# A change to a kernel

A Trainium2 kernel in raw Bass. Each change is traced through the code before it is run; then its result is given, and at the end why.

## The inputs

The reference program's inputs, by name, type and shape:

~~~text
L0_attn_x: float32 [4, 512, 128]
L0_attn_emb_weight: float32 [32, 16]
L0_attn_qkv_w: float32 [3072, 128]
L0_attn_o_w: float32 [128, 1024]
L0_ffn_router_w: float32 [160, 128]
L0_ffn_expert_bias: float32 [160]
L0_ffn_w_gate: float32 [160, 64, 128]
L0_ffn_w_down: float32 [160, 128, 64]
L0_ffn_w_gate_shared: float32 [64, 128]
L0_ffn_w_down_shared: float32 [128, 64]
L0_c: float32 [4, 128]
L0_wmod: float32 [128, 768]
~~~

## The kernel

This version passes the check below. Parts that the changes do not touch are left out, as marked.

~~~python
import math
from contextlib import ExitStack
import numpy as np
import concourse.bass as bass
from concourse import mybir
from concourse.alu_op_type import AluOpType as ALU
F32 = mybir.dt.float32
F32R = mybir.dt.float32r
ACT = mybir.ActivationFunctionType
AX = mybir.AxisListType
P = 128
B, S, D = 4, 512, 128
H, HD = 16, 64
NBUCKET, MAXDIST = 32, 128
E, I, TOPK = 160, 64, 8
ROUTED = 2.5
LN_EPS, SUM_EPS = 1e-5, 1e-9
T = B * S
QT = S // P
NT = T // P
HPAIRS = H // 2
UNITS = 2 * QT
EPAIRS = E // 2
STRIP = 2 * S - P
QKV = 3 * H * HD
HIGH, LOW = 0, 1
PASSES = ((HIGH, HIGH), (HIGH, LOW), (LOW, HIGH))
BANK_PROJ, BANK_S, BANK_T, BANK_O, BANK_Y = 0, 2, 4, 6, 7
BANK_ACC, BANK_G = 0, 4
DEPTH = 4
HALF = T // 2
ROUND = 2 * DEPTH
LAG = 3
def adaln_block(nc, x, emb, qkv_t, o_t, router_t, expert_bias, gate_t_in, down_t, gate_shared_t,
                down_shared_t, c_t, wmod, bucket_onehot, identity, out):
    G = HPAIRS * UNITS
    PAIR_STACKED = 8 * 16
    STACKED = PAIR_STACKED * HPAIRS // 2
    bias_rows = nc.dram_tensor("bias_rows", [H, 2 * S], F32, kind="Internal").ap()
    comb_rows = nc.dram_tensor("comb_rows", [EPAIRS, 2, T], F32, kind="Internal").ap()
    ctx = ExitStack()
    with ctx:
        def sb(name, shape, dt=F32):
            return ctx.enter_context(nc.sbuf_tensor(name, shape, dt))
        def sem(name):
            return ctx.enter_context(nc.semaphore(name))
        ps = ctx.enter_context(nc.psum_tensor("ps", [P, 8, 512], F32))
        ident = sb("ident", [P, P])
        x_all = sb("x_all", [P, B, QT * D])
        wT = sb("wT", [P, 2, QKV], F32R)
        woT = sb("woT", [P, HPAIRS, D])
        hT = sb("hT", [P, B, 2, S], F32R)
        hcur = sb("hcur", [P, 2, S], F32R)
        strips = sb("strips", [P, H * STRIP])
        PT = sb("PT", [P, 2, 2 * QT * S])
        work = PT[:, :, :].rearrange("p a n -> p (a n)")
        qk = sb("qk", [P, 4, S], F32R)
        qkL = qk[:, 0:2, :]
        qkH = qk[:, 2:4, :]
        stack = sb("stack", [P, 2, 2, 2, S], F32R)
        k_low = sb("k_low", [P, 2, S], F32R)
        kLow = (k_low[:, :, :], hT[:, 0, :, :])
        v_sb = sb("v_sb", [P, 2, QT, 4 * HD])
        prob = sb("prob", [P, UNITS, S])
        oT = sb("oT", [P, 2, S])
        yT = sb("yT", [P, S])
        nmax = sb("nmax", [P, UNITS])
        rsum = sb("rsum", [P, UNITS])
        rinv = sb("rinv", [P, UNITS])
        modT = sb("modT", [P, 6, B])
        gate_t = sb("gate_t", [P, 2, B])
        cT = sb("cT", [P, B])
        cS = sb("cS", [P, B])
        stats = sb("stats", [P, NT, 6])
        mv = sb("mv", [P, NT, 2])
        std = sb("std", [P, NT])
        rstd = sb("rstd", [P, NT])
        routerT = sb("routerT", [P, E])
        wgsT = sb("wgsT", [P, I])
        wdsT = sb("wdsT", [I, D])
        ebias = sb("ebias", [P, 2])
        values = v_sb[:, :, :, :].rearrange("p a t n -> p (a t n)")
        onehot = work[0:NBUCKET, 0:2 * S]
        row_sb = work[0:H, 2 * S:4 * S]
        xn = work[:, 2048:4096].rearrange("p (n d) -> p n d", d=D)
        qkv_in = work[:, 4096:4096 + QKV]
        h_full = (prob[:, 0, :], work[:, 4096 + QKV:4096 + QKV + S], work[:, 4096 + QKV + S:8192],
                  prob[:, UNITS - 1, :])
        wmod_sb = strips[:, 0:6 * D]
        emb_sb = strips[0:NBUCKET, 6 * D:6 * D + H]
        strip3 = strips[:, :].rearrange("p (h n) -> p h n", h=H)
        h2 = work[:, 0:2048].rearrange("p (c s) -> p c s", c=B)
        xn2 = work[:, 2048:4096].rearrange("p (n d) -> p n d", d=D)
        top8 = work[:, 6656:6784].rearrange("p (n k) -> p n k", k=TOPK)
        tsum = sb("tsum", [P, 2, NT])
        comb = strips[:, 0:NT * E].rearrange("p (n e) -> p n e", e=E)
        probsT = strips[:, NT * E:NT * E + T]
        probsT2 = strips[0:E - P, NT * E + T:NT * E + 2 * T]
        cb = strips[:, 0:DEPTH * T].rearrange("p (r t) -> p r t", r=DEPTH)
        combT = strips[:, 8192:8192 + T]
        combT2 = strips[0:E - P, 10240:10240 + T]
        w_in = strips[:, 12288:12288 + DEPTH * 2 * P].rearrange("p (r n) -> p r n", r=DEPTH)
        wT_flat = wT[:, :, :].rearrange("p a n -> p (a n)")
        w_parts = wT_flat[:, 0:DEPTH * 4 * P].rearrange("p (r m n) -> p r m n", r=DEPTH, m=2)
        silu = values.rearrange("p (a n) -> p a n", a=2)
        weighted = work[:, 0:4 * HALF].rearrange("p (a n) -> p a n", n=HALF)
        h_high = stack[:, :, :, :, :].rearrange("p a b c s -> p (a b c s)").rearrange("p (a n) -> p a n", n=HALF)
        h_low = wT_flat[:, 2 * HALF:6 * HALF].rearrange("p (a n) -> p a n", n=HALF)
        hw = prob[:, 0:B, :]
        ld = {n: sem("ld_" + n) for n in ("ident", "c", "wmod", "emb", "onehot", "x0", "x", "qkv0", "qkv1", "ow",
                                          "small", "row", "strips0", "strips1", "strips2", "strips3", "strips4", "hcur")}
        sil_done, mod_mm = sem("sil_done"), sem("mod_mm")
        row_mm, row_out = sem("row_mm"), sem("row_out")
        grp_mm, grp_high, grp_used = sem("grp_mm"), sem("grp_high"), sem("grp_used")
        var_done, std_done, xn_done, full_done = sem("var_done"), sem("std_done"), sem("xn_done"), sem("full_done")
        dve_step, s_stats = sem("dve_step"), sem("new_stats")
        w_high, w_split = sem("w_high"), sem("w_split")
        s_qk, s_qkh, s_qkl = sem("qk_projected"), sem("qk_high"), sem("qk_low")
        s_stack = [sem("stack_even"), sem("stack_odd")]
        s_s, s_ttr, s_exp, s_t = sem("scores"), sem("biased"), sem("exped"), sem("transposed")
        s_ca, s_cd = sem("copied_by_act"), sem("copied_by_dve")
        s_v, s_vc, s_pv = sem("v_projected"), sem("v_copied"), sem("pv_done")
        s_rinv, s_prob, s_o = sem("sums_inverted"), sem("normalised"), sem("o_copied")
        s_ymm, s_yg, s_ytr, s_x2 = sem("y_added"), sem("y_gated"), sem("y_transposed"), sem("x_updated")
        s_comb_late, s_first_rows = sem("combine_late"), sem("first_rows_loaded")
        s_back, s_kept = sem("probs_transposed"), sem("top_kept")
        s_lg, s_sig, s_comb, s_ctr, s_cev, s_cst = (sem("logits"), sem("sigmoid"), sem("combine"),
                                                    sem("comb_transposed"), sem("comb_copied"), sem("comb_stored"))
        s_sg, s_ss, s_sd = sem("shared_gate"), sem("shared_silu"), sem("shared_down")
        s_wi = [sem(f"weights_loaded{r}") for r in range(DEPTH)]
        s_cb = [sem(f"rows_loaded{r}") for r in range(DEPTH)]
        s_wh, s_w = sem("weights_high"), sem("weights_split")
        s_g, s_silu, s_mul, s_d = sem("gated"), sem("silu_done"), sem("weighted"), sem("down_done")
        s_hh, s_hl = sem("weighted_high"), sem("weighted_low")
        s_z, s_ztr, s_fin, s_out = sem("z_done"), sem("z_transposed"), sem("final"), sem("stored")
        QKV_STEPS = (0, 2, 4, 1, 3, 5)
        FIRST_ORDER = (0, 3, 1, 2)
        FIRST_BANKS = (BANK_S, BANK_O, BANK_Y, BANK_T + 1)
        STRIP_PARTS = (0, 2, 4, 8, 12)
        X2_AHEAD = 1
        def copied(b, g):
            return (s_ca if g % 2 == 0 else s_cd), b * (G // 2) + (g // 2 + 1)
        def copy_unit(copy, n, u):
            head, qt = divmod(u, QT)
            dst = PT[:, n % 2, head * QT * S:(head + 1) * QT * S].rearrange("p (k s) -> p k s", s=S)
            return copy(dst[:, :, qt * P:(qt + 1) * P],
                        ps[:, BANK_T + u % 2, :].rearrange("p (k s) -> p k s", s=P))
        LOGITS = (BANK_PROJ, BANK_S, BANK_PROJ, BANK_S)
        PROBS = (BANK_O, BANK_T, BANK_O, BANK_T)
        COMBS = (BANK_S, BANK_S, BANK_O, BANK_T)
        apart = sem("apart")
        block = ctx.enter_context(nc.Block())
        @block.sync
        def _(sp):
            def load_x(batches, name):
                sp.dma_start(x_all[:, batches, :].rearrange("p b (t d) -> p b t d", d=D),
                             x[batches].rearrange("b (t p) d -> p b t d", p=P)).then_inc(ld[name], 16)
            def load_qkv(part):
                sp.dma_start(qkv_in.rearrange("p (n c) -> p n c", n=3)[:, :, part * 512:(part + 1) * 512],
                             qkv_t.rearrange("p (n c) -> p n c", n=3)[:, :, part * 512:(part + 1) * 512]
                             ).then_inc(ld[f"qkv{part}"], 16)
            load_x(slice(0, 1), "x0")
            sp.dma_start(emb_sb, emb).then_inc(ld["emb"], 16)
            sp.dma_start(onehot, bucket_onehot).then_inc(ld["onehot"], 16)
            sp.dma_start(cT[:, :], c_t).then_inc(ld["c"], 16)
            sp.dma_start(wmod_sb, wmod).then_inc(ld["wmod"], 16)
            sp.dma_start(ident[:, :], identity).then_inc(ld["ident"], 16)
            load_qkv(0)
            load_x(slice(1, B), "x")
            sp.wait_ge(row_out, 2)
            sp.dma_start(bias_rows, row_sb).then_inc(ld["row"], 16)
            sp.wait_ge(ld["row"], 16)
            sp.wait_ge(mod_mm, 1)
            def load_strips(k):
                first, end = (STRIP_PARTS + (H,))[k:k + 2]
                src = bass.AP(bias_rows.tensor, first * 2 * S, [[1, P], [2 * S, end - first], [1, STRIP]])
                sp.dma_start(strip3[:, first:end, :], src).then_inc(ld[f"strips{k}"], 16)
            load_strips(0)
            load_qkv(1)
            def stack_pair(b, n):
                par = n % 2
                if n >= 2:
                    sp.wait_ge(s_s, b * G + UNITS * (n - 1))
                    sp.sem_inc(apart, 1)
                projected = b * HPAIRS + (n + 1)
                halves = ((0, slice(0, HD), slice(HD, P)), (1, slice(HD, P), slice(0, HD)))
                sp.wait_ge(s_qkh, projected)
                sp.sem_inc(apart, 1)
                for head, own, _ in halves:
                    sp.dma_start(stack[own, par, head, :, :].bitcast(F32),
                                 qkH[own, :, :].bitcast(F32)).then_inc(s_stack[par], 16)
                sp.wait_ge(s_qkl, projected)
                sp.sem_inc(apart, 1)
                for head, own, other in halves:
                    sp.dma_start(stack[other, par, head, :, :].bitcast(F32),
                                 qk[own, 0:4:3, :].bitcast(F32)).then_inc(s_stack[par], 16)
                    sp.dma_start(kLow[par][own, head, :].bitcast(F32),
                                 qkL[own, 1, :].bitcast(F32)).then_inc(s_stack[par], 16)
                    sp.dma_start(kLow[par][other, head, :].bitcast(F32),
                                 qkL[own, 1, :].bitcast(F32)).then_inc(s_stack[par], 16)
            stack_pair(0, 0)
            load_strips(1)
            sp.dma_start(woT[:, :, :], o_t.rearrange("(n p) d -> p n d", p=P)).then_inc(ld["ow"], 16)
            stack_pair(0, 1)
            load_strips(2)
            load_strips(3)
            stack_pair(0, 2)
            load_strips(4)
            stack_pair(0, 3)
            sp.dma_start(routerT[:, :], router_t).then_inc(ld["small"], 16)
            sp.dma_start(wgsT[:, :], gate_shared_t).then_inc(ld["small"], 16)
            sp.dma_start(wdsT[:, :], down_shared_t).then_inc(ld["small"], 16)
            sp.dma_start(ebias[:, 0:1], expert_bias[0:P, :]).then_inc(ld["small"], 16)
            sp.dma_start(ebias[0:E - P, 1:2], expert_bias[P:E, :]).then_inc(ld["small"], 16)
            for b in range(B - 1):
                for n in range(2, HPAIRS + 2):
                    if n == HPAIRS - 2:
                        sp.wait_ge(s_v, b * HPAIRS + HPAIRS)
                        sp.sem_inc(apart, 1)
                        sp.dma_start(hcur[:, :, :].bitcast(F32), hT[:, bass.ds(b + 1, 1), :, :].rearrange(
                            "p o l s -> p (o l) s").bitcast(F32)).then_inc(ld["hcur"], 16)
                    stack_pair(b, n + 2)
            for n in range(2, HPAIRS - 2):
                stack_pair(B - 1, n + 2)
            def load_weights(i, r):
                at = i * (DEPTH * P) + r * P
                sp.dma_start(w_in[:, r, 0:P], gate_t_in[:, bass.ds(at, P)]).then_inc(s_wi[r], 16)
                sp.dma_start(w_in[:, r, P:2 * P], down_t[bass.ds(at, P), :]).then_inc(s_wi[r], 16)
            def load_rows(i, r, tokens=slice(0, T), loaded=None):
                for half in range(2):
                    row = comb_rows[bass.ds(i * DEPTH + r, 1), half, tokens]
                    sp.dma_start(cb[half * I:(half + 1) * I, r, tokens], row.broadcast_to(
                        [I, tokens.stop - tokens.start])).then_inc(loaded or s_cb[r], 16)
            sp.wait_ge(s_ttr, B * G)
            for r in range(DEPTH):
                load_weights(0, r)
            flat = comb_rows.rearrange("n two t -> (n two) t")
            for b in range(B):
                sp.wait_ge(s_cev, 2 * (b + 1))
                sp.dma_start(flat[0:P, b * S:(b + 1) * S], combT[:, b * S:(b + 1) * S]).then_inc(s_cst, 16)
                sp.dma_start(flat[P:E, b * S:(b + 1) * S], combT2[:, b * S:(b + 1) * S]).then_inc(s_cst, 16)
                if b == 1:
                    sp.wait_ge(s_cst, 64)
                    load_rows(0, 0, slice(0, HALF), s_first_rows)
            sp.wait_ge(s_cst, 32 * B)
            load_rows(0, 0, slice(HALF, T))
            for r in range(1, DEPTH):
                load_rows(0, r)
            with sp.Fori(0, EPAIRS // DEPTH - 1) as i:
                for r in range(DEPTH):
                    sp.wait_ge(s_w, i * DEPTH + (r + 1))
                    sp.sem_inc(apart, 1)
                    load_weights(i + 1, r)
                    sp.wait_ge(s_mul, i * ROUND + 2 * (r + 1))
                    sp.sem_inc(apart, 1)
                    load_rows(i + 1, r)
            for b in range(B):
# ... lines 258 to 262 left out
        def _(pe):
# ... lines 264 to 275 left out
            def transpose_first(b):
                pe.wait_ge(xn_done, b + 1)
                for t in range(QT):
                    last = nc.tensor.transpose(ps[:, FIRST_BANKS[b], t * P:(t + 1) * P], xn[:, QT * b + t, :],
                                               ident[:, :])
                last.then_inc(grp_mm, 1)
# ... lines 282 to 295 left out
            def project_v(b, i):
                half, hp = i % 2, 2 * (i // 2) % HPAIRS
                pe.wait_ge(s_qkl, b * HPAIRS + max(i + 1, 2))
                for t in (2 * half, 2 * half + 1):
                    for k, (a, m) in enumerate(PASSES):
                        last = nc.tensor.matmul(
                            ps[:, BANK_PROJ + half, (t % 2) * 256:(t % 2 + 1) * 256],
                            hcur[:, a, t * P:(t + 1) * P],
                            wT[:, m, 2 * H * HD + hp * P:2 * H * HD + (hp + 2) * P],
                            start=k == 0, stop=k == 2)
                last.then_inc(s_v, 1)
            def scores(b, n, u):
                head, qt = divmod(u, QT)
                par, g = n % 2, n * UNITS + u
                if u == 0:
                    pe.wait_ge(s_stack[par], b * STACKED + PAIR_STACKED * (n // 2 + 1))
                if g >= 2:
                    pe.wait_ge(s_ttr, b * G + (g - 1))
                nc.tensor.matmul(ps[:, BANK_S + g % 2, :], stack[:, par, head, 0, qt * P:(qt + 1) * P],
                                 stack[:, par, head, 1, :], start=True, stop=False)
                nc.tensor.matmul(ps[:, BANK_S + g % 2, :], stack[:, par, head, 0, qt * P:(qt + 1) * P],
                                 kLow[par][:, head, :], start=False, stop=True).then_inc(s_s, 1)
            def transpose_probs(b, n, u):
                g = UNITS * n + u
                pe.wait_ge(s_prob, b * G + (g + 1))
                if g >= 2:
                    pe.wait_ge(*copied(b, g - 2))
                for kb in range(QT):
                    last = nc.tensor.transpose(ps[:, BANK_T + u % 2, kb * P:(kb + 1) * P],
                                               prob[:, u, kb * P:(kb + 1) * P], ident[:, :])
                last.then_inc(s_t, 1)
            def attend(b, n, kb):
                if kb == 0:
                    for unit in (UNITS - 2, UNITS - 1):
                        pe.wait_ge(*copied(b, UNITS * n + unit))
                    pe.wait_ge(s_vc, b * HPAIRS + (2 * (n // 2) + 2))
                    if n >= 1:
# ... lines 333 to 341 left out
            def project_out(b, n):
                hp = n % HPAIRS
                pe.wait_ge(s_o, b * HPAIRS + (n + 1))
                if hp == 0:
                    pe.wait_ge(s_x2, b + (n // HPAIRS + X2_AHEAD))
                nc.tensor.matmul(ps[:, BANK_Y, :], woT[:, hp, :], oT[:, n % 2, :], start=hp == 0,
                                 stop=hp == HPAIRS - 1, skip_group_check=True).then_inc(s_ymm, 1)
            def transpose_y(b):
                pe.wait_ge(s_yg, b + 1)
                for t in range(QT):
                    last = nc.tensor.transpose(ps[:, BANK_Y, t * P:(t + 1) * P], yT[:, t * P:(t + 1) * P], ident[:, :])
                last.then_inc(s_ytr, 1)
# ... lines 354 to 417 left out
            def transpose_normed(b):
                pe.wait_ge(xn_done, B + b + 1)
                for t in range(QT):
                    last = nc.tensor.transpose(ps[:, BANK_S + b, t * P:(t + 1) * P], xn2[:, QT * b + t, :], ident[:, :])
                last.then_inc(grp_mm, 1)
            def logits(b):
                pe.wait_ge(full_done, B + max(b, 1) + 1)
                if b >= 2:
                    pe.wait_ge(s_sig, 2 * (b - 1))
                nc.tensor.matmul(ps[:, LOGITS[b], :], routerT[:, 0:P], h2[:, b, :], start=True,
                                 stop=True).then_inc(s_lg, 1)
                nc.tensor.matmul(ps[0:E - P, LOGITS[b] + 1, :], routerT[:, P:E], h2[:, b, :], start=True,
                                 stop=True).then_inc(s_lg, 1)
            def transpose_sigmoids(b):
                pe.wait_ge(s_sig, 2 * (b + 1))
                if b >= 2:
                    pe.wait_ge(s_kept, b - 1)
                if b == 1:
                    pe.wait_ge(full_done, 2 * B)
                for t in range(QT):
                    at = ps[:, PROBS[b] + t // 2, (t % 2) * E:(t % 2 + 1) * E]
                    n = b * S + t * P
                    nc.tensor.transpose(at[:, 0:P], probsT[:, n:n + P], ident[:, :])
                    last = nc.tensor.transpose(at[:, P:E], probsT2[:, n:n + P], ident[0:E - P, 0:E - P])
                last.then_inc(s_back, 1)
# ... lines 443 to 471 left out
            def shared_gate(b):
                pe.wait_ge(s_sig, 2 * (2 + (b >= 2) + 1))
                nc.tensor.matmul(ps[0:I, BANK_ACC + b, :], wgsT[:, :], h2[:, b, :], start=True,
                                 stop=True).then_inc(s_sg, 1)
# ... lines 476 to 480 left out
            def shared_down(b):
                pe.wait_ge(s_ss, b + 1)
                return nc.tensor.matmul(ps[:, BANK_ACC + b, :], wdsT[:, :], hw[0:I, b, :], start=True, stop=False,
                                        skip_group_check=True)
# ... lines 485 to 493 left out
            def product(bank, weights, rows, start, stop):
                for k, (a, m) in enumerate(PASSES):
                    for c in range(2):
                        last = nc.tensor.matmul(ps[:, bank + c, :], weights(a), rows(m, c), start=start and k == 0,
                                                stop=stop and k == 2, skip_group_check=True)
                return last
            def gate(i, k):
                r, half = divmod(k, 2)
                return product(BANK_G + 2 * half, lambda a: w_parts[:, r, a, 0:P],
                               lambda m, c: hT[:, 2 * half + c, m, :], True, True)
            def down(k, stop):
                k = k % ROUND
                r, half = divmod(k, 2)
                ring = (h_high, h_low)
                return product(BANK_ACC + 2 * half, lambda a: w_parts[:, r, a, P:2 * P],
                               lambda m, c: ring[m][:, k % 4, c * S:(c + 1) * S], False, stop)
            def round_of(i, first):
                for k in range(ROUND):
                    r, half = divmod(k, 2)
                    if half == 0:
                        pe.wait_ge(s_w, i * DEPTH + (r + 1))
                    if not (first and k < 2):
                        pe.wait_ge(s_silu, i * ROUND + (k - 1))
                    gate(i, k).then_inc(s_g, 1)
                    if not (first and k < LAG):
                        pe.wait_ge(s_hl, i * ROUND + (k + 1 - LAG))
                        down(k - LAG, False).then_inc(s_d, 1)
# ... lines 521 to 538 left out
        def _(act):
            act.wait_ge(ld["c"], 16)
            nc.scalar.activation(cS[:, :], cT[:, :], ACT.Silu).then_inc(sil_done, 1)
            def deviation(tiles, count):
                act.wait_ge(var_done, count)
                nc.scalar.activation(std[:, tiles], mv[:, tiles, 1], ACT.Sqrt).then_inc(std_done, 1)
            def qkv_high(part):
                act.wait_ge(ld[f"qkv{part}"], 16)
                for k in QKV_STEPS[3 * part:3 * part + 3]:
                    nc.scalar.mul(wT[:, HIGH, k * 512:(k + 1) * 512], qkv_in[:, k * 512:(k + 1) * 512],
                                  HD ** -0.5 if k < 2 else 1.0).then_inc(w_high, 1)
            def first_high(n):
                b = FIRST_ORDER[n]
                act.wait_ge(full_done, n + 1)
                nc.scalar.copy(hcur[:, HIGH, :] if b == 0 else hT[:, b, HIGH, :], h_full[b]).then_inc(grp_high, 1)
# ... lines 554 to 559 left out
            def qk_high(b, n):
                act.wait_ge(s_qk, b * HPAIRS + (n + 1))
                if n >= 1:
                    act.wait_ge(s_stack[(n - 1) % 2], b * STACKED + PAIR_STACKED * ((n - 1) // 2 + 1))
                nc.scalar.copy(qkH[:, :, :], ps[:, BANK_PROJ:BANK_PROJ + 2, :]).then_inc(s_qkh, 1)
            def exponential(b, n, u):
                act.wait_ge(s_ttr, b * G + (UNITS * n + u + 1))
                nc.scalar.activation(prob[:, u, :], prob[:, u, :], ACT.Exp, bias=nmax[:, u:u + 1],
                                     scale=-1.0, accum_out=rsum[:, u:u + 1]).then_inc(s_exp, 1)
            def copy_probs(b, n, u):
                act.wait_ge(s_t, b * G + (UNITS * n + u + 1))
                if u == 0 and n >= 2:
                    act.wait_ge(s_pv, b * HPAIRS + (n - 1))
                copy_unit(nc.scalar.copy, n, u).then_inc(s_ca, 1)
            def copy_v(b, i):
                act.wait_ge(s_v, b * HPAIRS + (i + 1))
                half = i % 2
                nc.scalar.copy(v_sb[:, (i // 2) % 2, 2 * half:2 * half + 2, :].rearrange("p t n -> p (t n)"),
                               ps[:, BANK_PROJ + half, :]).then_inc(s_vc, 1)
            def pair(b, n, final=False):
                exponential(b, n, 0)
                exponential(b, n, 1)
                if n == 0:
                    qk_high(b, 1)
                if n >= 1:
                    copy_probs(b, n - 1, 4)
                exponential(b, n, 2)
                exponential(b, n, 3)
                if n == 0:
                    copy_v(b, 0)
                if not (final and n >= HPAIRS - 1):
                    copy_v(b, n + 1)
                if n >= 1:
                    copy_probs(b, n - 1, 6)
                exponential(b, n, 4)
                exponential(b, n, 5)
                if n == 0:
                    first_high(2)
                    first_high(3)
                copy_probs(b, n, 0)
                exponential(b, n, 6)
                exponential(b, n, 7)
                if not (final and n >= HPAIRS - 2):
                    qk_high(b, n + 2)
                copy_probs(b, n, 2)
            qk_high(0, 0)
            deviation(slice(QT, NT), 2)
            qkv_high(1)
            nc.scalar.activation(cS[:, 0:1], cT[:, 0:1], ACT.Exp)
            first_high(1)
            pair(0, 0)
            pair(0, 1)
            for b in range(B - 1):
                for n in range(2, HPAIRS + 2):
                    pair(b, n)
            for n in range(2, HPAIRS):
                pair(B - 1, n, True)
            copy_probs(B - 1, HPAIRS - 1, 4)
            copy_probs(B - 1, HPAIRS - 1, 6)
            deviation(slice(0, NT), 3)
            nc.scalar.activation(cS[:, 0:1], cT[:, 0:1], ACT.Sigmoid)
            def modulate(b):
                act.wait_ge(grp_mm, B + b + 1)
                nc.scalar.activation(h2[:, b, :], ps[:, BANK_S + b, :], ACT.Identity, bias=modT[:, 3, b:b + 1],
                                     scale=modT[:, 4, b:b + 1]).then_inc(full_done, 1)
            def sigmoids(b):
                for part, (rows, to) in enumerate(((slice(0, P), probsT), (slice(0, E - P), probsT2))):
                    act.wait_ge(s_lg, 2 * b + part + 1)
                    nc.scalar.activation(to[:, b * S:(b + 1) * S], ps[rows, LOGITS[b] + part, :], ACT.Sigmoid,
                                         bias=ebias[rows, part:part + 1]).then_inc(s_sig, 1)
            modulate(0)
            modulate(1)
            sigmoids(0)
            modulate(2)
            modulate(3)
            for b in range(1, B):
                sigmoids(b)
                nc.scalar.copy(hT[:, b - 1, HIGH, :], h2[:, b - 1, :]).then_inc(grp_high, 1)
            nc.scalar.copy(hT[:, B - 1, HIGH, :], h2[:, B - 1, :]).then_inc(grp_high, 1)
            def scale_comb(b):
                act.wait_ge(s_kept, b + 1)
                for t in range(QT * b, QT * (b + 1)):
                    last = nc.scalar.activation(comb[:, t, :], comb[:, t, :], ACT.Copy, scale=tsum[:, 1, t:t + 1])
                last.then_inc(s_comb, 1)
            def copy_comb(b):
                act.wait_ge(s_ctr, b + 1)
                bank = COMBS[b]
                nc.scalar.copy(combT[:, b * S:(b + 1) * S], ps[:, bank, :]).then_inc(s_cev, 1)
                nc.scalar.copy(combT2[:, b * S:(b + 1) * S], ps[0:E - P, bank + 1, :]).then_inc(s_cev, 1)
            for b in range(B):
                act.wait_ge(s_sg, b + 1)
                nc.scalar.activation(hw[0:I, b, :], ps[0:I, BANK_ACC + b, :], ACT.Silu).then_inc(s_ss, 1)
            scale_comb(0)
            scale_comb(1)
            for b in range(B):
                copy_comb(b)
            def weights_high(i, r):
                act.wait_ge(s_wi[r], i * 32 + 32)
                nc.scalar.copy(w_parts[:, r, HIGH, :], w_in[:, r, :]).then_inc(s_wh, 1)
            def product_high(i, k):
                act.wait_ge(s_mul, i * ROUND + (k + 1))
                nc.scalar.copy(h_high[:, k % 4, :], weighted[:, k % 4, :]).then_inc(s_hh, 1)
            def round_of(i, first, final):
                for k in range(ROUND):
                    r, half = divmod(k, 2)
                    act.wait_ge(s_g, i * ROUND + (k + 1))
                    if not (first and k < 2):
                        act.wait_ge(s_mul, i * ROUND + (k - 1))
                    nc.scalar.activation(silu[:, k % 2, :], ps[:, BANK_G + 2 * half:BANK_G + 2 * half + 2, :].rearrange(
                        "p c s -> p (c s)"), ACT.Silu).then_inc(s_silu, 1)
                    if not (first and k == 0):
                        product_high(i, k - 1)
                    if half == 1 and not (final and r >= DEPTH - 2):
                        weights_high(i + (r + 2) // DEPTH, (r + 2) % DEPTH)
            rounds = EPAIRS // DEPTH
            weights_high(0, 0)
            weights_high(0, 1)
            round_of(0, True, False)
            with act.Fori(1, rounds - 1) as i:
                round_of(i, False, False)
            round_of(rounds - 1, False, True)
            product_high(rounds, -1)
            for b in range(B):
                act.wait_ge(s_d, rounds * ROUND - (b < 2))
                nc.scalar.activation(hw[:, b, :], ps[:, BANK_ACC + b, :], ACT.Copy,
                                     scale=modT[:, 5, b:b + 1]).then_inc(s_z, 1)
        @block.gpsimd
        def _(pool):
            def normalise(b, n, u):
                if u % 2 == 0:
                    pool.wait_ge(s_rinv, b * (G // 2) + (UNITS * n + u) // 2 + 1)
                nc.gpsimd.tensor_scalar(prob[:, u, :], prob[:, u, :], rinv[:, u:u + 1], None,
                                        ALU.mult).then_inc(s_prob, 1)
            for b in range(B):
                for n in range(HPAIRS):
                    for u in range(UNITS):
                        normalise(b, n, u)
        @block.vector
        def _(dve):
            steps = [0]
            def then(ins):
                steps[0] += 1
                ins.then_inc(dve_step, 1)
                dve.wait_ge(dve_step, steps[0])
            def statistics(b):
                for t in range(QT):
                    last = nc.vector.bn_stats(stats[:, QT * b + t, :], x_all[:, b, t * D:(t + 1) * D])
                then(last)
                for t in range(QT):
                    last = nc.vector.bn_aggr(mv[:, QT * b + t, :], stats[:, QT * b + t, :])
                return last
            def add_eps(tiles):
                nc.vector.tensor_scalar_add(mv[:, tiles, 1], mv[:, tiles, 1], LN_EPS).then_inc(var_done, 1)
            def invert_deviation(tiles, count):
                dve.wait_ge(std_done, count)
                then(nc.vector.reciprocal(rstd[:, tiles], std[:, tiles]))
            def norm(b, dst):
                for n in range(QT * b, QT * (b + 1)):
                    last = nc.vector.tensor_scalar(dst[:, n, :], x_all[:, b, (n % QT) * D:(n % QT + 1) * D],
                                                   mv[:, n, 0:1], rstd[:, n:n + 1], ALU.subtract, ALU.mult)
                last.then_inc(xn_done, 1)
            def qkv_low(n):
                k = QKV_STEPS[n]
                dve.wait_ge(w_high, n + 1)
                nc.vector.scalar_tensor_tensor(
                    out=wT[:, LOW, k * 512:(k + 1) * 512], in0=qkv_in[:, k * 512:(k + 1) * 512],
                    scalar=HD ** -0.5 if k < 2 else 1.0, in1=wT[:, HIGH, k * 512:(k + 1) * 512].bitcast(F32),
                    op0=ALU.mult, op1=ALU.subtract).then_inc(w_split, 1)
            def modulate(n):
                b = FIRST_ORDER[n]
                dve.wait_ge(grp_mm, b + 1)
                nc.vector.tensor_scalar(h_full[b], ps[:, FIRST_BANKS[b], :], modT[:, 1, b:b + 1], modT[:, 0, b:b + 1],
                                        ALU.mult, ALU.add).then_inc(full_done, 1)
            def modulated_low(n, dst, src):
                dve.wait_ge(grp_high, n + 1)
                nc.vector.tensor_tensor(dst[:, LOW, :], src, dst[:, HIGH, :].bitcast(F32),
                                        ALU.subtract).then_inc(grp_used, 1)
            def first_low(n):
                b = FIRST_ORDER[n]
                modulated_low(n, hcur if b == 0 else hT[:, b, :, :], h_full[b])
            def sign_gates():
                for j in (2, 5):
                    then(nc.vector.tensor_scalar(gate_t[:, 0, :], modT[:, j, :], 0.0, 2.0, ALU.is_ge, ALU.mult))
                    then(nc.vector.scalar_tensor_tensor(out=gate_t[:, 1, :], in0=modT[:, j, :], scalar=-1.0,
                                                        in1=modT[:, j, :], op0=ALU.mult, op1=ALU.max))
                    then(nc.vector.tensor_scalar(gate_t[:, 1, :], gate_t[:, 1, :], 0.25, None, ALU.max))
                    then(nc.vector.scalar_tensor_tensor(out=modT[:, j, :], in0=gate_t[:, 0, :], scalar=-1.0,
                                                        in1=gate_t[:, 1, :], op0=ALU.add, op1=ALU.mult))
            dve.wait_ge(ld["x0"], 16)
            then(statistics(0))
            add_eps(slice(0, QT))
            invert_deviation(slice(0, QT), 1)
            norm(0, xn)
            dve.wait_ge(mod_mm, 1)
            then(nc.vector.tensor_copy(modT[:, :, :].rearrange("p j b -> p (j b)"), ps[:, BANK_O, 0:6 * B]))
            for j in (1, 4):
                then(nc.vector.tensor_scalar_add(modT[:, j, :], modT[:, j, :], 1.0))
            modulate(0)
            for n in range(3):
                qkv_low(n)
            first_low(0)
            dve.wait_ge(ld["x"], 16)
            for b in range(1, 3):
                then(statistics(b))
            nc.vector.memset(gate_t[:, 1, 1:2], 0.0).then_inc(s_x2, X2_AHEAD)
            def qk_low(b, n):
                dve.wait_ge(s_qkh, b * HPAIRS + (n + 1))
                nc.vector.tensor_tensor(qkL[:, :, :], ps[:, BANK_PROJ:BANK_PROJ + 2, :],
                                        qkH[:, :, :].bitcast(F32), ALU.subtract).then_inc(s_qkl, 1)
            def add_bias(b, n, u):
                head, qt = divmod(u, QT)
                g = UNITS * n + u
                dve.wait_ge(s_s, b * G + (g + 1))
                if g == UNITS - 1:
                    dve.wait_ge(grp_used, 2)
                if n >= 1:
                    dve.wait_ge(s_t, b * G + (g - UNITS + 1))
                dve.sem_inc(apart, 1)
                if u == 0 and 2 * n in STRIP_PARTS:
                    dve.wait_ge(ld[f"strips{STRIP_PARTS.index(2 * n)}"], 16)
                at = strip3[:, 2 * (n % HPAIRS) + head, qt * P:qt * P + S]
                backwards = bass.AP(at.tensor, at.offset + S - 1, [list(at.ap[0]), [-1, S]])
                nc.vector.tensor_tensor_reduce(out=prob[:, u, :], in0=ps[:, BANK_S + u % 2, :],
                                               in1=backwards, scale=-1.0, scalar=3.0e38,
                                               op0=ALU.add, op1=ALU.min,
                                               accum_out=nmax[:, u:u + 1]).then_inc(s_ttr, 1)
            def copy_probs(b, n, u):
                dve.wait_ge(s_t, b * G + (UNITS * n + u + 1))
                if u == 1 and n >= 2:
                    dve.wait_ge(s_pv, b * HPAIRS + (n - 1))
                copy_unit(nc.vector.tensor_copy, n, u).then_inc(s_cd, 1)
            def invert_sums(b, n, u):
                g = UNITS * n + u
                dve.wait_ge(s_exp, b * G + (g + 2))
                if n >= 1:
                    dve.wait_ge(s_prob, b * G + (g - UNITS + 2))
                nc.vector.reciprocal(rinv[:, u:u + 2], rsum[:, u:u + 2]).then_inc(s_rinv, 1)
            def copy_o(b, n):
                dve.wait_ge(s_pv, b * HPAIRS + (n + 1))
                if n >= 2:
                    dve.wait_ge(s_ymm, b * HPAIRS + (n - 1))
                nc.vector.tensor_copy(oT[:, n % 2, :], ps[:, BANK_O, :]).then_inc(s_o, 1)
            def gate_y(b):
                dve.wait_ge(s_ymm, b * HPAIRS + HPAIRS)
                nc.vector.tensor_scalar(yT[:, :], ps[:, BANK_Y, :], modT[:, 2, bass.ds(b, 1)], None,
                                        ALU.mult).then_inc(s_yg, 1)
            def new_statistics(b):
                dve.wait_ge(s_x2, b + (1 + X2_AHEAD))
                for t in range(QT):
                    last = nc.vector.bn_stats(
                        stats[:, bass.ds(b * QT + t, 1), :].rearrange("p o k -> p (o k)"),
                        x_all[:, bass.ds(b, 1), t * D:(t + 1) * D].rearrange("p o d -> p (o d)"))
                last.then_inc(s_stats, 1)
            def update_x(b):
                dve.wait_ge(s_ytr, b + 1)
                x_b = x_all[:, bass.ds(b, 1), :].rearrange("p o n -> p (o n)")
                nc.vector.tensor_tensor(x_b, x_b, ps[:, BANK_Y, :], ALU.add).then_inc(s_x2, 1)
            def pair(b, n, final=False):
                add_bias(b, n, 0)
                add_bias(b, n, 1)
                if n == 0:
                    first_low(1)
                    qk_low(b, 1)
                if n == 2 and b >= 1:
                    update_x(b - 1)
                    new_statistics(b - 1)
                invert_sums(b, n, 0)
                if n >= 2:
                    copy_o(b, n - 2)
                if n >= 1:
                    copy_probs(b, n - 1, 5)
                add_bias(b, n, 2)
                add_bias(b, n, 3)
                if n == 0:
                    modulate(2)
                    modulate(3)
                invert_sums(b, n, 2)
                if n >= 1:
                    copy_probs(b, n - 1, 7)
                add_bias(b, n, 4)
                add_bias(b, n, 5)
                if n == HPAIRS + 1:
                    gate_y(b)
                if n == 0:
                    qkv_low(3)
                    qkv_low(4)
                    qkv_low(5)
                invert_sums(b, n, 4)
                copy_probs(b, n, 1)
                add_bias(b, n, 6)
                add_bias(b, n, 7)
                if n == 0:
                    first_low(2)
                    first_low(3)
                invert_sums(b, n, 6)
                copy_probs(b, n, 3)
                if not (final and n >= HPAIRS - 2):
                    qk_low(b, n + 2)
            qk_low(0, 0)
            then(statistics(3))
            add_eps(slice(QT, NT))
            invert_deviation(slice(QT, NT), 2)
            for b in range(1, B):
                norm(b, xn)
            modulate(1)
            pair(0, 0)
            pair(0, 1)
            sign_gates()
            for b in range(B - 1):
                for n in range(2, HPAIRS + 2):
                    pair(b, n)
            for n in range(2, HPAIRS):
                pair(B - 1, n, True)
            copy_o(B - 1, HPAIRS - 2)
            copy_probs(B - 1, HPAIRS - 1, 5)
            copy_probs(B - 1, HPAIRS - 1, 7)
            copy_o(B - 1, HPAIRS - 1)
            gate_y(B - 1)
            update_x(B - 1)
            new_statistics(B - 1)
            dve.wait_ge(s_stats, B)
            for n in range(NT):
                last = nc.vector.bn_aggr(mv[:, n, :], stats[:, n, :])
            then(last)
            add_eps(slice(0, NT))
            invert_deviation(slice(0, NT), 3)
            for b in range(B):
                norm(b, xn2)
            def keep_top(b):
                first = QT * b
                tiles = slice(first, first + QT)
                banks = PROBS[b]
                probs = [ps[:, banks + t // 2, (t % 2) * E:(t % 2 + 1) * E] for t in range(QT)]
                dve.wait_ge(s_back, b + 1)
                for t in range(QT):
                    last = nc.vector.max(top8[:, first + t, :], probs[t])
                then(last)
                sums, scales = tsum[:, 0, tiles], tsum[:, 1, tiles]
                def replace(t):
                    return nc.vector.match_replace(comb[:, first + t, :], top8[:, first + t, :], probs[t], 0.0)
                nc.vector.tensor_reduce(sums, top8[:, tiles, :], AX.X, ALU.add).then_inc(dve_step, 1)
                replace(0)
                dve.wait_ge(dve_step, steps[0] + 1)
                nc.vector.tensor_scalar_add(sums, sums, SUM_EPS).then_inc(dve_step, 1)
                replace(1)
                dve.wait_ge(dve_step, steps[0] + 2)
                nc.vector.reciprocal(scales, sums).then_inc(dve_step, 1)
                replace(2)
                dve.wait_ge(dve_step, steps[0] + 3)
                nc.vector.tensor_scalar(scales, scales, ROUTED, None, ALU.mult).then_inc(dve_step, 1)
                steps[0] += 4
                then(replace(3))
                nc.vector.tensor_tensor(comb[:, tiles, :].rearrange("p (k n) e -> p k (n e)", k=2),
                                        ps[:, banks:banks + 2, 0:2 * E],
                                        comb[:, tiles, :].rearrange("p (k n) e -> p k (n e)", k=2),
                                        ALU.subtract).then_inc(s_kept, 1)
            for b in range(B):
                keep_top(b)
            for b in range(2, B):
                dve.wait_ge(s_kept, b + 1)
                for t in range(QT * b, QT * (b + 1)):
                    last = nc.vector.tensor_scalar(comb[:, t, :], comb[:, t, :], tsum[:, 1, t:t + 1], None, ALU.mult)
                last.then_inc(s_comb_late, 1)
            for b in range(B):
                modulated_low(B + b, hT[:, b, :, :], h2[:, b, :])
            def weights_low(i, r):
                dve.wait_ge(s_wh, i * DEPTH + (r + 1))
                nc.vector.tensor_tensor(w_parts[:, r, LOW, :], w_in[:, r, :], w_parts[:, r, HIGH, :].bitcast(F32),
                                        ALU.subtract).then_inc(s_w, 1)
            def product_low(i, k):
                dve.wait_ge(s_hh, i * ROUND + (k + 1))
                nc.vector.tensor_tensor(h_low[:, k % 4, :], weighted[:, k % 4, :], h_high[:, k % 4, :].bitcast(F32),
                                        ALU.subtract).then_inc(s_hl, 1)
            def round_of(i, first, final):
                for k in range(ROUND):
                    r, half = divmod(k, 2)
                    if first and k == 0:
                        dve.wait_ge(s_first_rows, 32)
                    elif half == 0 or (first and k == 1):
                        dve.wait_ge(s_cb[r], i * 32 + 32)
                    dve.wait_ge(s_silu, i * ROUND + (k + 1))
                    if not (first and k < 4):
                        dve.wait_ge(s_hl, i * ROUND + (k - 3))
                    nc.vector.tensor_tensor(weighted[:, k % 4, :], silu[:, k % 2, :],
                                            cb[:, r, half * HALF:(half + 1) * HALF], ALU.mult).then_inc(s_mul, 1)
                    if not (first and k == 0):
                        product_low(i, k - 1)
                    if half == 1 and not (final and r >= DEPTH - 2):
                        weights_low(i + (r + 2) // DEPTH, (r + 2) % DEPTH)
            rounds = EPAIRS // DEPTH
            weights_low(0, 0)
            weights_low(0, 1)
            dve.wait_ge(s_sd, 1)
            round_of(0, True, False)
            with dve.Fori(1, rounds - 1) as i:
                round_of(i, False, False)
            round_of(rounds - 1, False, True)
            product_low(rounds, -1)
            for b in range(B):
                dve.wait_ge(s_ztr, b + 1)
                nc.vector.tensor_tensor(x_all[:, b, :], x_all[:, b, :], ps[:, BANK_G + b % 2, :],
                                        ALU.add).then_inc(s_fin, 1)
def bucket_table():
    half = NBUCKET // 2
    exact = half // 2
    table = np.zeros((NBUCKET, 2 * S), np.float32)
    for col in range(2 * S - 1):
        rel = (S - 1) - col
        n = abs(rel)
        bucket = n
        if n >= exact:
            ratio, bucket = MAXDIST // exact, exact
            while bucket < half - 1 and n ** (half - exact) >= exact ** (half - exact) * ratio ** (bucket + 1 - exact):
                bucket += 1
        table[bucket + (half if rel > 0 else 0), col] = 1.0
    return table
_LAYOUT = {
    "L0_attn_x": None,
    "L0_attn_emb_weight": None,
# ... lines 979 to 989 left out
def kernel(**inputs):
# ... lines 991 to 997 left out
    for name, a in given:
        arrays[f"in_{name}"] = a
        args.append(nc.dram_tensor(f"in_{name}", a.shape, mybir.dt.from_np(a.dtype), kind="ExternalInput").ap())
    out = nc.dram_tensor("out_block", (B, S, D), F32, kind="ExternalOutput").ap()
# ... lines 1002 to 1005 left out
~~~

## The check

Each version is built for the chip and then run in the instruction-level simulator with its race detector on. The run must end, and the outputs must be finite and agree with the reference within bounds. A version can fail by a data race, a semaphore race, a deadlock, NaN or inf, wrong values, a read of memory that it has not written, or a refusal by the build. The simulator fills memory that was never written with NaN and refuses most reads of bytes that still belong to an earlier tile.

## Change 1, to the kernel above

~~~diff
--- before.py
+++ after.py
@@ -67,6 +67,7 @@
         nmax = sb("nmax", [P, UNITS])
         rsum = sb("rsum", [P, UNITS])
         rinv = sb("rinv", [P, UNITS])
+        minus_one = sb("minus_one", [P, 2])
         modT = sb("modT", [P, 6, B])
         gate_t = sb("gate_t", [P, 2, B])
         cT = sb("cT", [P, B])
@@ -686,10 +687,15 @@
         @block.gpsimd
         def _(pool):
             def normalise(b, n, u):
+                g = UNITS * n + u
                 if u % 2 == 0:
-                    pool.wait_ge(s_rinv, b * (G // 2) + (UNITS * n + u) // 2 + 1)
+                    pool.wait_ge(s_exp, b * G + (g + 2))
+                    nc.gpsimd.tensor_tensor(rinv[:, u:u + 2], rsum[:, u:u + 2], minus_one[:, :], ALU.pow).then_inc(s_rinv, 1)
+                    pool.wait_ge(s_rinv, b * (G // 2) + g // 2 + 1)
                 nc.gpsimd.tensor_scalar(prob[:, u, :], prob[:, u, :], rinv[:, u:u + 1], None,
                                         ALU.mult).then_inc(s_prob, 1)
+            nc.gpsimd.memset(minus_one[:, :], -1.0).then_inc(apart, 1)
+            pool.wait_ge(apart, 1)
             for b in range(B):
                 for n in range(HPAIRS):
                     for u in range(UNITS):
@@ -788,12 +794,6 @@
                 if u == 1 and n >= 2:
                     dve.wait_ge(s_pv, b * HPAIRS + (n - 1))
                 copy_unit(nc.vector.tensor_copy, n, u).then_inc(s_cd, 1)
-            def invert_sums(b, n, u):
-                g = UNITS * n + u
-                dve.wait_ge(s_exp, b * G + (g + 2))
-                if n >= 1:
-                    dve.wait_ge(s_prob, b * G + (g - UNITS + 2))
-                nc.vector.reciprocal(rinv[:, u:u + 2], rsum[:, u:u + 2]).then_inc(s_rinv, 1)
             def copy_o(b, n):
                 dve.wait_ge(s_pv, b * HPAIRS + (n + 1))
                 if n >= 2:
@@ -823,7 +823,6 @@
                 if n == 2 and b >= 1:
                     update_x(b - 1)
                     new_statistics(b - 1)
-                invert_sums(b, n, 0)
                 if n >= 2:
                     copy_o(b, n - 2)
                 if n >= 1:
@@ -833,7 +832,6 @@
                 if n == 0:
                     modulate(2)
                     modulate(3)
-                invert_sums(b, n, 2)
                 if n >= 1:
                     copy_probs(b, n - 1, 7)
                 add_bias(b, n, 4)
@@ -844,14 +842,12 @@
                     qkv_low(3)
                     qkv_low(4)
                     qkv_low(5)
-                invert_sums(b, n, 4)
                 copy_probs(b, n, 1)
                 add_bias(b, n, 6)
                 add_bias(b, n, 7)
                 if n == 0:
                     first_low(2)
                     first_low(3)
-                invert_sums(b, n, 6)
                 copy_probs(b, n, 3)
                 if not (final and n >= HPAIRS - 2):
                     qk_low(b, n + 2)
~~~

### Trace

1. The diff, hunk by hunk.
- Hunk 1 adds SBUF tensor `minus_one`, [128, 2] fp32.
- Hunk 2, Pool `normalise`: for even `u` it waits `s_exp >= b*G + g + 2`, computes `rinv[:, u:u+2] = rsum[:, u:u+2] pow minus_one`, increments `s_rinv` and waits on it. Before the loop come a memset of `minus_one` with `.then_inc(apart, 1)` and `pool.wait_ge(apart, 1)`.
- Hunk 3 removes DVE `invert_sums`, with its waits on `s_exp` and `s_prob` and its increment of `s_rinv`.
- Hunks 4 to 6 remove the four calls `invert_sums(b, n, 0/2/4/6)` from DVE `pair`.

2. Constants and operands. G = 8 × 8 = 64 and UNITS = 8. The new tensor is 8 bytes per partition. The three operands of the new `tensor_tensor` are SBUF, fp32, [128, 2], so Pool's lack of a PSUM port does not matter. On `ALU.pow` for GpSimd the Trainium skill does not say, so a refusal by the build stays an open possibility.

3. Counts on Pool. Pool runs n = 0..7 per b, so its index is N = 64b + g.
- b=0, n=0, u=0: waits `s_exp >= 2`, then `s_rinv >= 1`.
- b=1, n=3, u=4: g = 28, waits `s_exp >= 94`, `s_rinv >= 47`.
- b=3, n=7, u=6: waits `s_exp >= 256`, `s_rinv >= 128`.
ACT issues 8 exponentials per pair, over 2 + 24 + 6 = 32 pairs, which makes 256. ACT's pair (b, 8) has index 64(b+1), the same as Pool's (b+1, 0). Pool is now the only incrementer of `s_rinv`, one per even unit, so each wait names its own pow. The counts agree.

4. The new wait on `apart`. Which increments can meet `pool.wait_ge(apart, 1)`? The intended one is the memset's. Two other engines increment the same semaphore:
- sync, in `stack_pair`: `sp.wait_ge(s_qkh, projected)` then `sp.sem_inc(apart, 1)`, first in `stack_pair(0, 0)`;
- DVE, in every `add_bias`: `dve.sem_inc(apart, 1)`.
In the passing version no printed line waits on `apart`, so it carried no ordering. Now a wait for 1 faces three producers. Is the memset's increment ordered before the others? The sync increment follows `s_qkh >= 1`, which is ACT's `qk_high(0, 0)` behind `s_qk`, and that follows loads, DVE and PE work. The first Pool product that another engine waits on is `s_prob`, in `transpose_probs`, and that comes after the scores that need `stack_pair(0, 0)`. No printed line puts the sync increment behind the memset. In time the memset is Pool's first instruction and waits on nothing, while sync's increment comes after many DMAs and matmuls. The wait therefore most likely passes on the memset's increment, with the others arriving long after, above the threshold. By the code alone, though, the wait can be met by different increments, and only timing selects the right one. The pow reads `minus_one` only through this wait. This is a possible semaphore race, met at the start of the run if it is flagged.

5. Reads of `rsum` and `prob` by Pool. `exponential` writes `prob[:, u, :]` and `accum_out=rsum[:, u:u + 1]` and increments `s_exp`. The wait for g + 2 covers units g and g + 1, so the odd unit's `tensor_scalar` is covered too. Next, can the exponential of unit g + 8 overwrite `rsum[:, u]` before pow reads it? It waits `s_ttr >= g + 9`. That `add_bias` waits `s_t >= g + 1`, and `transpose_probs` waits `s_prob >= g + 1`. That `tensor_scalar` sits behind the `s_rinv` wait. The chain closes it.

6. Overwrite of `rinv`. The removed `dve.wait_ge(s_prob, b * G + (g - UNITS + 2))` kept the new reciprocal behind the previous pair's readers. For pow at g = 8, `s_exp >= 10` implies `add_bias` of unit 9, which waited `s_t >= 2`, which needed `s_prob >= 2`. Both readers of `rinv[:, 0:2]` are then complete. DVE's only n = 0 is the first pair overall, so the `n >= 1` wait holds on every later pair.

7. What the removed `s_exp` waits ordered on DVE. `invert_sums(b, n, u)` put all later DVE work behind exponentials u and u + 1. The later writes in `pair` are taken in turn.
- `nmax[:, u]` and `prob[:, u]` in `add_bias`: `s_t >= g - 7` implies `s_prob`, which implies `s_exp`. Closed.
- `qk_low(b, n + 2)` waits `s_qkh`, which ACT increments after exponential 7 of pair n. `qk_high` also waited `s_stack` for the DMAs that read `qkL`.
- `qkv_low(3..5)` waits `w_high`; `first_low` waits `grp_high`; `copy_probs` and `copy_o` keep their own waits.
- `modulate(2)` and `modulate(3)` in pair (0, 0) need their own step.

8. `modulate(2)` has b = `FIRST_ORDER[2]` = 1 and writes `h_full[1]` = `work[:, 7168:7680]`, reading bank 6. `modulate(3)` has b = 2 and writes `work[:, 7680:8192]`, reading bank 7. `qkv_in` is 4096..7168, `xn` is 2048..4096, and `onehot` and `row_sb` lie below 2048. No ACT instruction before exponentials 0 and 1 touches those columns: `first_high(1)` reads `prob[:, 7, :]`, and `add_bias` of unit 7 is held by `grp_used >= 2`. `grp_mm >= b + 1` covers the banks. Bank 6 was the `mod_mm` target, and DVE read it earlier. The use of bank 6 by the modulation matmuls and the PE order are left out. On the printed lines, the dropped wait protected nothing here.

9. Deadlock. DVE loses waits and gains none. Pool now waits on `s_exp` directly, where before it waited through DVE on the same count. The `apart` wait is met by Pool's own memset at the latest. No cycle is added.

10. Values. `rsum` is at least 1, since the row maximum contributes exp(0). Its power −1 is finite and equals the reciprocal up to rounding.

11. Weighing. The data paths for `rsum`, `rinv`, `prob` and `nmax` close through the `s_t`, `s_prob` and `s_exp` chain, and the counts match. What remains is `pool.wait_ge(apart, 1)`: three engines increment `apart`, and no line orders the sync and DVE increments against the memset's or against the wait. It is the first new synchronisation in the run, and it is a wait that different increments can meet. A refusal of `ALU.pow` would come earlier but rests on no printed line. A pass remains possible if only the increment that met the wait in this schedule is judged. The forecast is a semaphore race on `apart`.

Verdict before the run: it fails with a semaphore race (chance of passing: 36 in 100).

### Result

The version failed with a semaphore race.

~~~text
SemaphoreRace: SP (I-67) increments semaphore 187:apart from 1 to 2 and is not ordered after Pool (I-5654)'s wait for it >= 1, which can be met by Pool (I-5652) (incremented it to 1) and also by this update: on hardware the wait may pass after either.
~~~

## Trying a fix

Step 4 found this fault. The message's I-5652 is Pool's memset, I-5654 is `pool.wait_ge(apart, 1)`, and I-67 is an SP `sem_inc(apart, 1)`. One repair is a semaphore that only the memset increments.

~~~diff
--- before.py
+++ after.py
@@ -151,4 +151,5 @@
         COMBS = (BANK_S, BANK_S, BANK_O, BANK_T)
         apart = sem("apart")
+        s_minus = sem("minus_one_set")
         block = ctx.enter_context(nc.Block())
         @block.sync
@@ -695,6 +696,6 @@
                 nc.gpsimd.tensor_scalar(prob[:, u, :], prob[:, u, :], rinv[:, u:u + 1], None,
                                         ALU.mult).then_inc(s_prob, 1)
-            nc.gpsimd.memset(minus_one[:, :], -1.0).then_inc(apart, 1)
-            pool.wait_ge(apart, 1)
+            nc.gpsimd.memset(minus_one[:, :], -1.0).then_inc(s_minus, 1)
+            pool.wait_ge(s_minus, 1)
             for b in range(B):
                 for n in range(HPAIRS):
~~~

With one producer and one increment, the wait for `s_minus >= 1` can be met only by the memset, and `apart` again has no printed waiter. The new risks are one more semaphore, where `apart` is number 187 of the 256 on the core, of which some are reserved, and an ordering that the removed DVE waits gave and left-out lines needed. The printed chains for `rsum`, `rinv` and `prob` close, and the message shows that the build accepted `ALU.pow`, so a pass is likely. Chance of passing: 87 in 100.

The patched version passed the check.

The pass confirms that `s_minus`, raised by the memset alone, removes the ambiguous wait; the patched version was not run on a chip. The patch cures the fault: the wait now means that the memset has completed. It adds no order beyond that and gives up no part of the change, only one more semaphore. No other printed line waits on `apart`, so no second place needs mending.

## Why change 1 failed

The rule, from the message and the settled reading of a wait for at least a count: an increment that the wait did not count, and that can meet it in place of a counted one, is safe only when it is ordered after the wait or after the increments that the wait counted. The SP increment had neither order.

Before the change the same `sem_inc` lines were harmless, because no printed line waited on `apart`.

Harm on a chip is not settled (not run). It would need the memset still unfinished when `s_exp` reaches 2. The Trainium skill, GPSIMD Engine Reference, warns of stale reads between different Q7 cores, while here the memset and the pow cover the same partitions from start 0.

The trace in hindsight. Step 4 decided it, by finding the SP increment in `stack_pair(0, 0)` unordered against the memset and the wait. Step 11 overstates one point: the DVE increments in `add_bias` for `n >= 1` follow the wait on `s_t`, which follows `s_prob` and so Pool's wait on `apart`. Its claim that no line orders the increments holds only for the early ones. The counts 94, 47, 256 and 128 and the columns 7168 to 8192 recompute.

The result settles two doubts. The build accepts `ALU.pow` in this fp32 `tensor_tensor` on GpSimd, left open in steps 2 and 11. The check also judges a later increment, not just the one that met the wait in this schedule, which step 11 left open.

Step 7 sets out to take the later writes in `pair` in turn, but its list leaves out `gate_y`, `update_x` and `new_statistics`, which also keep their own waits. Step 8 rested partly on left-out PE lines and said so. Its claim about ACT's earlier instructions also passes over the left-out ACT lines 554 to 559, which it did not say. The patched version keeps the removals examined in steps 5 to 8 and passes in the simulator.

To carry over. When a change adds a wait on an existing semaphore, list every `then_inc` and `sem_inc` on it across all engines, and check that none can bring the count to the threshold before the intended producer has completed. A semaphore that other engines increment in no order against the producer or the wait, like `apart`, cannot signal one instruction's completion to a wait that their increments can also meet.
